# A change to a kernel

A Trainium2 kernel in raw Bass. Each change is traced through the code before it is run; then its result is given, and at the end why.

## The inputs

From the reference program:

~~~python
kernel_name = 'mk_recurrent_d2_jaxref_r4_be57a7'
~~~

The reference program's inputs, by name, type and shape:

~~~text
L0_attn_x: float32 [2, 2048, 256]
L0_attn_Wq: float32 [256, 256]
L0_attn_Wk: float32 [256, 256]
L0_attn_Wv: float32 [256, 256]
L0_attn_Wo: float32 [256, 256]
L0_ffn_router_w: float32 [256, 8]
L0_ffn_w1: float32 [8, 256, 1024]
L0_ffn_w2: float32 [8, 1024, 256]
L1_attn_W_qkv: float32 [256, 3072]
L1_attn_W_out: float32 [1024, 256]
L1_ffn_Wr: float32 [8, 256]
L1_ffn_We: float32 [8, 256, 256]
~~~

## The kernel

This version passes the check below. Parts that the changes do not touch are left out, as marked.

~~~python
from contextlib import ExitStack
import concourse.bass as bass
from concourse import mybir
F32 = mybir.dt.float32
BF16 = mybir.dt.bfloat16
F32R = mybir.dt.float32r
U32 = mybir.dt.uint32
I32 = mybir.dt.int32
ALU = mybir.AluOpType
ACT = mybir.ActivationFunctionType
X = mybir.AxisListType.X
P = 128
B, S, D = 2, 2048, 256
T = B * S
NT = T // P
CH = 512
TC = CH // P
NC = T // CH
KD = D // P
E = 8
# ... lines 21 to 25 left out
HD = D // H
F = 1024
FT = F // P
CAP0 = T // E
# ... lines 30 to 34 left out
QR = 6 * HD
MR = QR + 3
PARTS = ((0, 0), (0, 1), (1, 0))
DH = 64
J = H * DH
CAP1 = int(S * 2 / E * 1.5) + 1
def wait(eng, sem, value):
    if isinstance(value, int) and value <= 0:
        return
    eng.wait_ge(sem, value)
# ... lines 45 to 50 left out
class Chain:
    def __init__(self, eng, sem):
        self.eng, self.sem, self.base, self.k = eng, sem, 0, 0
    def link(self, ins):
        self.k += 1
        ins.then_inc(self.sem, 1)
        self.eng.wait_ge(self.sem, self.base + self.k)
# ... lines 58 to 66 left out
def build_constants(nc, keep):
    with ExitStack() as ctx:
# ... lines 69 to 72 left out
        def _(pool):
            ch = Chain(pool, pool_step)
            ch.link(pool.memset(keep["identity"][:, :], 0.0))
            ch.link(pool.affine_select(out=keep["identity"][:, :], in_=keep["identity"][:, :], compare_op=ALU.not_equal,
                                       fill=1.0, base=0, pattern=[[-1, P]], channel_multiplier=1))
            ch.link(pool.tensor_copy(keep["identity16"][:, :], keep["identity"][:, :]))
            ch.link(pool.memset(keep["ones16"][:, :], 1.0))
            ch.link(pool.affine_select(out=keep["before16"][:, :], in_=keep["ones16"][:, :], compare_op=ALU.is_gt,
                                       fill=0.0, base=0, pattern=[[1, P]], channel_multiplier=-1))
            ch.link(pool.memset(keep["zero16"][:, :], 0.0))
            ch.link(pool.affine_select(out=keep["mask_qk"][:, :], in_=keep["zero16"][:, :], compare_op=ALU.is_ge,
                                       fill=NEG, base=0, pattern=[[-1, P]], channel_multiplier=1))
            ch.link(pool.iota(keep["expert"][:, :, :], pattern=[[1, E], [0, NT]], base=0, channel_multiplier=0,
                              allow_small_or_imprecise_dtypes=True))
            ch.link(pool.iota(keep["expert8"][:, :, :], pattern=[[1, E], [0, NT]], base=E, channel_multiplier=0,
# ... lines 88 to 92 left out
def first_max(vec, ch, keep, logits, out_max, equal, first, onehot):
    ch.link(vec.tensor_reduce(out_max, logits.rearrange("p e t -> p t e"), X, ALU.max))
    ch.link(vec.tensor_tensor(equal, logits, out_max.unsqueeze(1).to_broadcast([P, E, NT]), ALU.is_equal))
    ch.link(vec.scalar_tensor_tensor(out=equal, in0=equal, scalar=-float(E), in1=keep["expert8"][:, :, :],
                                     op0=ALU.mult, op1=ALU.add))
    ch.link(vec.tensor_reduce(first, equal.rearrange("p e t -> p t e"), X, ALU.min))
    ch.link(vec.tensor_tensor(onehot, keep["expert"][:, :, :], first.unsqueeze(1).to_broadcast([P, E, NT]), ALU.is_equal))
def places(vec, ch, keep, running, tile_before, tile_total, total, scanned, place):
# ... lines 101 to 104 left out
    ch.link(vec.tensor_tensor(scanned, scanned, total, ALU.subtract))
# ... lines 106 to 119 left out
def low_part(eng, low, src, high):
    return eng.tensor_tensor(low, src, high.bitcast(F32), ALU.subtract)
# ... lines 122 to 126 left out
        ch.link(vec.scalar_tensor_tensor(out=half, in0=out, scalar=-0.5, in1=out, op0=ALU.mult, op1=ALU.mult))
        ch.link(vec.tensor_tensor(half, half, value, ALU.mult))
        ch.link(vec.scalar_tensor_tensor(out=out, in0=half, scalar=1.5, in1=out, op0=ALU.add, op1=ALU.mult))
ROOT_STEPS = 12
NORM_STEPS = ROOT_STEPS + 3
def layer_norm(vec, ch, src, dst, stats, mv, var, half, rstd, spare, before_write):
    for t in range(TC):
        ins = vec.bn_stats(stats[:, t, :], src[:, t, :])
# ... lines 135 to 137 left out
        ins = vec.bn_aggr(mv[:, t, :], stats[:, t, :])
# ... lines 139 to 142 left out
    for t in range(TC):
        ins = vec.tensor_scalar(dst[:, t, :], src[:, t, :], mv[:, t, 0:1], rstd[:, t:t + 1], ALU.subtract, ALU.mult)
    return ins
def stage_project(nc, io, keep, dram, early):
    with ExitStack() as ctx:
# ... lines 148 to 165 left out
        pst = [st.ps(f"pst{k}", [P, CH]) for k in range(KD)]
# ... lines 167 to 183 left out
        def _(pool):
# ... lines 185 to 187 left out
            ch.link(pool.memset(early.kb[QR:MR, :, :], 1.0))
# ... lines 189 to 236 left out
        def _(vec):
# ... lines 238 to 246 left out
            def normalise(c, n, u):
# ... lines 248 to 251 left out
                ch.base, ch.k = NORM_STEPS * c, 0
                layer_norm(vec, ch, xin[:, u, :, :], xn[:, u, :, :], stats[:, u, :, :], mv[:, u, :, :], var[:, u, :],
                           half[:, u, :], rstd[:, u, :], spare[:, :], before_write).then_inc(xn_ready, 1)
            def front(c, n, u):
                vec.wait_ge(high_ready, c + 1)
                wait(vec, v_ready, TC * ago(c))
                for k in range(KD):
                    ins = vec.tensor_tensor(xnt[u][1][:, k, :], pst[k][:, :], xnt[u][0][:, k, :].bitcast(F32), ALU.subtract)
# ... lines 260 to 262 left out
            def back(c, n, u):
                def rest_of(m):
                    wait(vec, parts_ready, 4 * (c - 1) + m + 1)
                    vec.wait_ge(first_part, 4 * c + m + 1)
                    vec.scalar_tensor_tensor(out=rest[:, m, :], in0=psq[m][:, :], scalar=HD ** -0.5 if m < 2 else 1.0,
                                             in1=parts[:, u, m, 0, :], op0=ALU.mult, op1=ALU.subtract).then_inc(rest_ready, 1)
                def third(m):
                    vec.wait_ge(second_part, 4 * c + m + 1)
                    vec.tensor_tensor(parts[:, u, m, 2, :], rest[:, m, :], parts[:, u, m, 1, :], ALU.subtract
# ... lines 272 to 280 left out
        def _(act):
            def front(c, n, u):
                act.wait_ge(turned, c + 1)
                wait(act, v_ready, TC * ago(c))
                act.copy(xnt[u][0][:, 0, :], pst[0][:, :])
                act.copy(xnt[u][0][:, 1, :], pst[1][:, :]).then_inc(high_ready, 1)
            def back(c, n, u):
# ... lines 288 to 292 left out
                def second(m):
                    act.wait_ge(rest_ready, 4 * c + m + 1)
                    act.copy(parts[:, u, m, 1, :], rest[:, m, :]).then_inc(second_part, 1)
                def take_v(t):
# ... lines 297 to 299 left out
                    act.copy(vout[:, u, t, :], psv[t % 2][:, 0:D])
                    act.copy(logits[:, :, bass.ds(c * TC + t, 1)].rearrange("p e t -> p (e t)"),
# ... lines 302 to 310 left out
        def _(pe):
            def product(bank, stationary, moving):
                pairs = [(k, a, b) for k in range(KD) for a, b in ((0, 0), (1, 0), (0, 1))]
                for n, (k, a, b) in enumerate(pairs):
                    ins = pe.matmul(bank, stationary(a, k), moving(b, k), start=(n == 0), stop=(n == len(pairs) - 1))
                return ins
            def front(c, n, u):
                pe.wait_ge(xn_ready, c + 1)
                wait(pe, xnt_ready, c)
                for t in range(TC):
                    for k in range(KD):
                        ins = pe.transpose(pst[k][:, t * P:(t + 1) * P], xn[:, u, t, k * P:(k + 1) * P],
                                           keep["identity"][:, :])
# ... lines 324 to 343 left out
def attention_plan():
# ... lines 345 to 366 left out
    steps, late, found, routed = [], [], 0, 0
# ... lines 368 to 370 left out
    def advance(done, turn_later):
        nonlocal found, routed
        while found < wanted(done) * whole:
# ... lines 374 to 379 left out
            steps.append(u)
            if u[0] == "A":
                found += cost(u[2:])
                if u[1] >= ROUTE_AT and routed < ROUTE_STEPS:
                    steps.append(("RT", routed))
# ... lines 385 to 387 left out
    for n, (g, c, j) in enumerate(pairs):
        for h in range(GH):
            steps.append(("S", g, c, j, h))
# ... lines 391 to 394 left out
            while late and late[0][1] <= 0:
                steps.append(late.pop(0)[0])
        if n:
            pg, pc, pj = pairs[n - 1]
            steps.append(("PV", pg, pc, pj))
            if pj == TC * (pc + 1) - 1:
                steps.append(("COPY", pg, pc))
                late.append([("O", pg, pc), 6])
    g, c, j = pairs[-1]
    steps += [u for u, _ in late] + [("PV", g, c, j), ("COPY", g, c), ("O", g, c)]
    plan, r = [], 0
    for s in steps:
# ... lines 407 to 409 left out
RING = 3
# ... lines 411 to 434 left out
def stage_attention(nc, io, keep, dram, early):
# ... lines 436 to 442 left out
    with ExitStack() as ctx:
# ... lines 444 to 471 left out
        s_ready, exp_done, pv_done = st.sem("s_ready"), st.sem("exp_done"), st.sem("pv_done")
# ... lines 473 to 482 left out
        def _(pool):
# ... lines 484 to 486 left out
            ch.link(pool.memset(kb[1][QR:MR, :, :], 1.0))
# ... lines 488 to 498 left out
            for s, r in plan:
# ... lines 500 to 511 left out
                if s[0] == "S" and s[4] % 2 == 1:
                    _, g, c, j, h = s
                    if j >= TC * c:
# ... lines 515 to 517 left out
                        pool.affine_select(out=seen, in_=seen, compare_op=ALU.is_ge, fill=0.0, base=0,
# ... lines 519 to 522 left out
        def _(sp):
            def load(g):
                load_group(sp, dram, qa, kb, v_rows, g, loaded[g % 2], v_loaded[g % 2])
            def store_rows(g, c, r):
                sp.wait_ge(ring_taken, r + 1)
                for part in range(3):
                    sp.dma_start(qa[g % 2][QR + part:QR + part + 1, c, :, :].rearrange("o h (i q) -> o (h i) q", q=P),
# ... lines 530 to 544 left out
        def _(pe):
            def a_step(s, r):
# ... lines 547 to 549 left out
                u, bank = g % 2, ring[r % RING]
                wait(pe, ring_taken, r + 1 - RING)
                ins = pe.matmul(bank[:, 0:keys], qa[u][0:QR, i // TC, h, (i % TC) * P:(i % TC + 1) * P],
                                kb[u][0:QR, h, k * CH:k * CH + keys], start=True, stop=not diagonal)
                if diagonal:
                    ins = pe.matmul(bank[:, keys - P:keys], keep["identity16"][:, :], keep["mask_qk"][:, :],
# ... lines 556 to 560 left out
            for s, r in plan:
# ... lines 562 to 580 left out
                elif s[0] == "S":
# ... lines 582 to 596 left out
                    if e == 1:
                        ins.then_inc(s_ready, 1)
                        idx += 1
                elif s[0] == "PV":
# ... lines 601 to 619 left out
                elif s[0] == "O":
                    pe.wait_ge(sums_copied, QC * s[1] + s[2] + 1)
                    wait(pe, ring_taken, r + 1 - RING)
                    for t in range(TC):
                        ins = pe.transpose(ring[r % RING][:, t * P:(t + 1) * P], sums[:, t * P:(t + 1) * P],
                                           keep["identity"][:, :])
                    ins.then_inc(ring_full, 1)
        @block.scalar
        def _(act):
# ... lines 629 to 636 left out
            for s, r in plan:
# ... lines 638 to 642 left out
                elif s[0] == "S" and s[4] % 2 == 1:
                    _, g, c, j, h = s
                    lo = max(0, j - TC * c) * P
                    act.wait_ge(s_ready, idx + 1)
# ... lines 647 to 649 left out
                elif s[0] == "PV":
                    pv += 1
                elif s[0] == "COPY":
# ... lines 653 to 655 left out
                    act.copy(sums[:, :], acc[:, :]).then_inc(sums_copied, 1)
# ... lines 657 to 661 left out
        def _(vec):
# ... lines 663 to 665 left out
            den, kept, chosen, clipped, slot = (small[:, k, :] for k in range(5))
# ... lines 667 to 669 left out
            def route(n, r):
                if n == 0:
                    ch.link(vec.tensor_reduce(top[:, :], L.rearrange(by_tile), X, ALU.max))
# ... lines 673 to 677 left out
                elif n == 3:
                    ch.link(vec.tensor_reduce(first[:, :], equal.rearrange(by_tile), X, ALU.min))
                elif n == 4:
                    ch.link(vec.tensor_tensor(onehot, keep["expert"][:, :, :], spread(first[:, :]), ALU.is_equal))
                elif n == 5:
                    vec.tensor_copy(onehot16[:, :, :], onehot).then_inc(onehot_ready, 1)
                    vec.tensor_tensor(shifted, L, spread(top[:, :]), ALU.subtract).then_inc(shifted_ready, 1)
# ... lines 685 to 692 left out
                elif n == 8:
                    ch.link(vec.tensor_tensor(scanned, scanned, total, ALU.subtract))
# ... lines 695 to 698 left out
                elif n == 11:
                    ch.link(vec.tensor_reduce(chosen, place.rearrange(by_tile), X, ALU.add))
                elif n == 12:
                    vec.wait_ge(exp_ready, 1)
                    ch.link(vec.tensor_reduce(den, expd.rearrange(by_tile), X, ALU.add))
# ... lines 704 to 711 left out
                elif n == 17:
                    ch.link(vec.scalar_tensor_tensor(out=slot, in0=first[:, :], scalar=float(CAP0), in1=clipped,
                                                     op0=ALU.mult, op1=ALU.add))
                elif n == 18:
                    ch.link(vec.tensor_copy(keep["slot_get"][:, :], slot))
                elif n == 19:
                    ch.link(vec.scalar_tensor_tensor(out=clipped, in0=kept, scalar=-SKIP, in1=slot,
# ... lines 719 to 723 left out
            for s, r in plan:
                bank = ring[r % RING]
                if s[0] == "A":
# ... lines 727 to 729 left out
                    vec.tensor_reduce(best[:, i // TC, h * TC + i % TC, k:k + 1], bank[:, 0:keys], X, ALU.max
                                      ).then_inc(ring_taken, 1)
                elif s[0] == "M":
                    c = s[2]
                    vec.wait_ge(ring_taken, r)
                    ch.link(vec.tensor_reduce(neg[:, :], best[:, c, :, 0:c + 1], X, ALU.max, negate=True))
                    ch.link(vec.tensor_copy(neg_parts[:, 0, :], neg[:, :]))
                    ch.link(vec.tensor_tensor(neg_rest[:, :], neg[:, :], neg_parts[:, 0, :], ALU.subtract))
                    ch.link(vec.tensor_copy(neg_parts[:, 1, :], neg_rest[:, :]))
                    vec.tensor_tensor(neg_parts[:, 2, :], neg_rest[:, :], neg_parts[:, 1, :], ALU.subtract
                                      ).then_inc(m_split, 1)
                elif s[0] == "MT":
# ... lines 742 to 744 left out
                    vec.tensor_copy(neg_rows[:, c % 2, :], bank[0:3 * GH * TC, 0:P // 2].bitcast(BF16)).then_inc(ring_taken, 1)
                elif s[0] == "RT":
                    route(s[1], r)
                elif s[0] == "O":
                    _, g, c = s
                    vec.wait_ge(ring_full, r + 1)
                    t4 = bank[:, :].rearrange("p (t h x) -> p t h x", t=TC, h=GH)
# ... lines 752 to 756 left out
def stage_experts(nc, io, keep, dram):
    ST = CAP0 // P
    PIECES = 2 * KD
    with ExitStack() as ctx:
# ... lines 761 to 770 left out
        pst = [st.ps(f"pst{k}", [P, CAP0]) for k in range(KD)]
# ... lines 772 to 775 left out
        turned, turn_high, rows_ready = st.sem("turned"), st.sem("turn_high"), st.sem("rows_ready")
# ... lines 777 to 788 left out
        def weight_piece(u, m):
            if m < KD:
                return w1[u][:, m, :], w1_r[u][0][:, m, :], w1_r[u][1][:, m, :]
            some = slice((m - KD) * FT // KD, (m - KD + 1) * FT // KD)
            return w2[u][:, some, :], w2_r[u][0][:, some, :], w2_r[u][1][:, some, :]
        def low_piece(eng, e, u, m, ready):
            src, high, low = weight_piece(u, m)
            eng.wait_ge(w_high, PIECES * e + m + 1)
            eng.tensor_tensor(low, src, high.bitcast(F32), ALU.subtract).then_inc(ready, 1)
# ... lines 798 to 821 left out
        def _(pe):
            def turn(e, u, landed_count):
                pe.wait_ge(landed[u], landed_count)
                wait(pe, rows_ready, e)
                for t in range(ST):
                    for k in range(KD):
                        ins = pe.transpose(pst[k][:, t * P:(t + 1) * P], rows[:, u, t, k * P:(k + 1) * P],
                                           keep["identity"][:, :])
                ins.then_inc(turned, 1)
            turn(0, 0, 48)
            for e, u, i, last in experts(pe):
# ... lines 833 to 844 left out
                if not last:
                    turn(e + 1, 1 - u, 48 * (i + 1 + u))
# ... lines 847 to 857 left out
        def _(act):
            def high_piece(u, m):
                src, high, _ = weight_piece(u, m)
                act.copy(high, src).then_inc(w_high, 1)
            def high_rows(e, u):
                act.wait_ge(turned, e + 1)
                wait(act, h_ready, FT * (e - 1))
                act.copy(rows_r[u][0][:, 0, :], pst[0][:, :])
                act.copy(rows_r[u][0][:, 1, :], pst[1][:, :]).then_inc(turn_high, 1)
# ... lines 867 to 869 left out
            for e, u, i, last in experts(act):
                for f in range(FT):
# ... lines 872 to 877 left out
                    act.copy(hidden[u][0][:, f, :], gelu[:, f % 4, :]).then_inc(h_high, 1)
# ... lines 879 to 888 left out
        def _(vec):
            def low_rows(e, u):
                vec.wait_ge(turn_high, e + 1)
                for k in range(KD):
                    ins = vec.tensor_tensor(rows_r[u][1][:, k, :], pst[k][:, :], rows_r[u][0][:, k, :].bitcast(F32),
                                            ALU.subtract)
# ... lines 895 to 898 left out
            for e, u, i, last in experts(vec):
                for f in range(FT):
                    vec.wait_ge(h_high, FT * e + f + 1)
                    vec.tensor_tensor(hidden[u][1][:, f, :], gelu[:, f % 4, :], hidden[u][0][:, f, :].bitcast(F32),
                                      ALU.subtract).then_inc(hidden_ready, 1)
# ... lines 904 to 910 left out
def stage_join(nc, io, keep, dram):
    with ExitStack() as ctx:
# ... lines 913 to 934 left out
        pst = [st.ps(f"pst{k}", [P, CH]) for k in range(KD)]
# ... lines 936 to 939 left out
        EARLY = 6
        piece = st.sb("piece", [P, EARLY, J])
        pieces = []
        for k in range(KD):
            for n in range(3):
                at = slice(n * J, (n + 1) * J)
                pieces.append((io["w_qkv"][k * P:(k + 1) * P, at], *(keep["wqkv"][r][:, k, at] for r in range(2))))
            for n in range(E * D // J):
                es = slice(n * J // D, (n + 1) * J // D)
# ... lines 949 to 956 left out
        o_turned, ot_ready, s_ready, silu_ready = (st.sem("o_turned"), st.sem("ot_ready"), st.sem("s_ready"),
# ... lines 958 to 972 left out
        def _(sp):
# ... lines 974 to 983 left out
            def load_piece(m):
                into = piece[:, m % EARLY, :]
                if len(pieces[m][0].shape) == 3:
                    into = into.rearrange("p (e d) -> p e d", d=D)
                if m >= EARLY:
                    sp.wait_ge(piece_ready, m - EARLY + 1)
                sp.dma_start(into, pieces[m][0]).then_inc(piece_landed[m % EARLY], 16)
# ... lines 991 to 1025 left out
        def _(pe):
# ... lines 1027 to 1035 left out
            def front(c, n, u):
                pe.wait_ge(in_landed[u], 32 * (n + 1))
                wait(pe, ot_ready, c)
                for t in range(TC):
                    for k in range(KD):
                        ins = pe.transpose(pst[k][:, t * P:(t + 1) * P], oin[:, u, t, k * P:(k + 1) * P],
                                           keep["identity"][:, :])
# ... lines 1043 to 1051 left out
                ins.then_inc(s_ready, 1)
            def back(c, n, u):
                pe.wait_ge(xn_ready, c + 1)
                wait(pe, xnt_ready, c)
                for t in range(TC):
                    for k in range(KD):
                        ins = pe.transpose(psx[k][:, t * P:(t + 1) * P], xn[:, u, t, k * P:(k + 1) * P],
                                           keep["identity"][:, :])
# ... lines 1060 to 1068 left out
        def _(act):
            def high_piece(m):
                act.wait_ge(piece_landed[m % EARLY], 16 * (m // EARLY + 1))
                act.copy(pieces[m][1], piece[:, m % EARLY, :]).then_inc(piece_high, 1)
            def take_logits(c):
                act.wait_ge(l_ready, c + 1)
                act.copy(logits[:, :, bass.ds(c * TC, TC)].rearrange("p e t -> p t e"), psl[:, :, :]).then_inc(l_taken, 1)
            def front(c, n, u):
                act.wait_ge(o_turned, c + 1)
                wait(act, s_ready, ago(c))
                act.copy(ot[:, u, 0, :], pst[0][:, :])
                act.copy(ot[:, u, 1, :], pst[1][:, :]).then_inc(ot_ready, 1)
# ... lines 1081 to 1088 left out
            def back(c, n, u):
                act.wait_ge(x_turned, c + 1)
                wait(act, xnt_stored[u], 16 * n)
                act.copy(xnt[:, u, 0, :], psx[0][:, :])
                act.copy(xnt[:, u, 1, :], psx[1][:, :]).then_inc(xnt_ready, 1)
# ... lines 1094 to 1105 left out
        def _(vec):
            ch = Chain(vec, dve_step)
            def front(c, n, u):
                ch.base, ch.k = NORM_STEPS * c, 0
                vec.wait_ge(s_ready, c + 1)
# ... lines 1111 to 1124 left out
            ch.base, ch.k = NORM_STEPS * NC, 0
# ... lines 1126 to 1131 left out
            ch.link(vec.tensor_tensor(b["both"], b["onehot0"], b["onehot1"], ALU.add))
            vec.tensor_copy(both16[:, :, :], b["both"]).then_inc(onehot_ready, 1)
            vec.tensor_tensor(s["gap"], s["top1"], s["top0"], ALU.subtract).then_inc(gap_ready, 1)
            vec.wait_ge(ratio_ready, 1)
            ch.link(vec.tensor_scalar(s["den"], s["ratio"], 1.0, None, ALU.add))
            ch.link(vec.reciprocal(s["w0"], s["den"]))
            ch.link(vec.tensor_tensor(s["w1"], s["ratio"], s["w0"], ALU.mult))
            vec.wait_ge(counted, 1)
            places(vec, ch, keep, "running1", psc[:, 0, :], psc[:, 1, :], b["total"], b["scanned"], b["place"])
            ch.link(vec.tensor_scalar(b["fits"], b["place"], float(CAP1), None, ALU.is_lt))
            for w, oh in (("w0", "onehot0"), ("w1", "onehot1")):
                ch.link(vec.tensor_tensor(b[oh], b[oh], s[w].unsqueeze(1).to_broadcast([P, E, NT]), ALU.mult))
            ch.link(vec.tensor_tensor(b["both"], b["onehot0"], b["onehot1"], ALU.add))
# ... lines 1145 to 1151 stand in the diff
    for p in range(PAIRS):
        steps.append(("S", p))
        if p >= 1:
            steps.append(("N", p - 1))
        steps += fillers[p]
        if p >= 3:
# ... lines 1158 to 1165 stand in the diff
        return "act"
    if s[0] == "E":
        return "dve"
    if s[0] == "T":
        return "act"
    return "dve"
class Uses:
    def __init__(self, kinds, ahead, steps):
        self.kinds = kinds
        self.ahead = ahead
        self.every = [s for s in steps if s[0] in kinds]
        assert len(ahead) % 2 == 0 and len(self.every) % 2 == 0
    def emptied(self, who, t):
        return sum(emptier(s) == who for s in self.ahead) + t * sum(emptier(s) == who for s in self.every)
    def filled(self, t):
        return len(self.ahead) + t * len(self.every)
    def within(self, order, n, who=None):
        mine = [s for s in order if s[0] in self.kinds][:n]
        return len([s for s in mine if who is None or emptier(s) == who])
    def index(self, order, step):
        return [s for s in order if s[0] in self.kinds].index(step)
# ... lines 1187 to 1195 stand in the diff
        rope = st.sb("rope", [P, 2, 3, DH // 2])
        masks = st.sb("masks", [P, 4, P])
        xnt = st.sb("xnt", [P, 2, KD, P])
        xr = [st.sb(f"xr{r}", [P, 2, KD, P], F32R) for r in range(2)]
        x1 = st.sb("x1", [P, 2, D])
        raw = st.sb("raw", [P, 2, J])
        rot = st.sb("rot", [P, 2, J])
        crossed = st.sb("crossed", [P, 2, J])
        v = [st.sb(f"v{k}", [P, J]) for k in range(3)]
        qs = st.sb("qs", [P, PAIRS, 2, P], F32R)
        ks = st.sb("ks", [P, PAIRS, 2, 2, P], F32R)
        kl = st.sb("kl", [P, PAIRS, 2, 2, P], F32R)
        top = st.sb("top", [P, 2, PAIRS])
        rows = st.sb("rows", [P, 2, PAIRS])
        inv = st.sb("inv", [P, 2, PAIRS])
        probs = st.sb("probs", [P, 4, 2, 2 * P])
        pt = st.sb("pt", [P, 2, 4, P])
        ot = st.sb("ot", [P, PAIRS, P])
# ... lines 1214 to 1218 left out
        pst = [st.ps(f"pst{k}", [P, 4, P]) for k in range(2)]
# ... lines 1220 to 1222 left out
        x_high, x_ready, turn_high = st.sem("x_high"), st.sem("x_ready"), st.sem("turn_high")
# ... lines 1224 to 1226 left out
        work_ready, s_ready, t_ready = st.sem("work_ready"), st.sem("s_ready"), st.sem("t_ready")
        work_taken = {w: st.sem("work_taken_" + w) for w in ("act", "dve")}
        turn_taken = {w: st.sem("turn_taken_" + w) for w in ("act", "dve")}
# ... lines 1230 to 1232 left out
        q_rotated, k_rotated = st.sem("q_rotated"), st.sem("k_rotated")
# ... lines 1234 to 1239 left out
        def tiles(eng):
            for t in range(NT):
                yield t, t % 2, t // 2, steps if t < NT - 2 else (ending_steps, last_steps)[t % 2]
# ... lines 1243 to 1245 left out
        def heads(ap):
            return ap.rearrange("p (h s x) -> p h s x", s=2, x=DH // 2)
        wide = [P, H, DH // 2]
        def rotary(eng, r, n, table):
# ... lines 1250 to 1254 left out
            half = slice((n % 2) * J // 2, (n % 2 + 1) * J // 2)
            if n < 4:
                return eng.tensor_tensor(rot[:, r, half].rearrange("p (h x) -> p h x", x=DH // 2),
                                         src[:, half].rearrange("p (h x) -> p h x", x=DH // 2),
                                         cos.unsqueeze(1).to_broadcast([P, H, DH // 2]), ALU.mult)
            return eng.tensor_tensor(rot[:, r, half], rot[:, r, half], crossed[:, r, half], ALU.add)
        @block.sync
        def _(sp):
            def load_x(at, u):
                sp.dma_start(xnt[:, u, :, :], dram["xnt1"][:, :, bass.ds(at, P)].rearrange("k p n -> p k n")
                             ).then_inc(xt_landed[u], 16)
            def load_rope(at, u):
                sp.dma_start(rope[:, u, :, :], io["rope"][bass.ds(at, P), :, :]).then_inc(rope_landed[u], 16)
            for u in range(2):
                load_x(u * P, u)
                load_rope(u * P, u)
            for t, u, i, order in tiles(sp):
                at = snap(sp, t * P)
                if not (isinstance(t, int) and t >= NT - 2):
# ... lines 1274 to 1281 stand in the diff
            for u in range(2):
                sp.wait_ge(stored[u], 16 * (NT // 2))
        @block.gpsimd
        def _(pool):
            ch = Chain(pool, pool_step)
            def low_rows(tile, u):
                pool.wait_ge(x_high, tile + 1)
                pool.tensor_tensor(xr[1][:, u, :, :], xnt[:, u, :, :], xr[0][:, u, :, :].bitcast(F32), ALU.subtract
                                   ).then_inc(x_ready, 1)
            def rotate(n, t, taken, table, landed):
# ... lines 1292 to 1301 stand in the diff
            low_rows(0, 0)
            ch.link(pool.memset(masks[:, 0:3, :], 0.0))
            for own in (0, 2):
                ch.link(pool.affine_select(out=masks[:, own, :], in_=masks[:, own, :], compare_op=ALU.is_ge, fill=FAR, base=0,
                                           pattern=[[-1, P]], channel_multiplier=1))
            ch.link(pool.affine_select(out=masks[:, 1, :], in_=masks[:, 1, :], compare_op=ALU.is_ge, fill=FAR, base=0,
                                       pattern=[[1, P]], channel_multiplier=-1))
            ch.link(pool.memset(masks[:, 3, :], FAR))
            pool.memset(v[2][:, :], 0.0).then_inc(pool_set, 1)
            low_rows(1, 1)
            pool.wait_ge(pool_set, 1)
            for n in range(6):
# ... lines 1314 to 1320 stand in the diff
                        wait(pool, inv_ready, PAIRS * t + p + 1)
                        pool.tensor_tensor(probs[:, p % 4, :, :], probs[:, p % 4, :, :],
                                           inv[:, :, p:p + 1].to_broadcast([P, 2, 2 * P]), ALU.mult).then_inc(p_ready, 1)
                    elif s[0] == "KR":
                        rotate(s[1], t, work.emptied("act", t) + 4, 1 - u, 16 * (i + 1 + u))
                    elif s[0] == "X":
                        low_rows(t + 2, u)
        @block.tensor
        def _(pe):
            def bank_free(use, taken, order, t, n):
                if n < 2:
                    for who in ("act", "dve"):
                        wait(pe, taken[who], use.emptied(who, t))
                else:
                    before = [s for s in order if s[0] in use.kinds][n - 2]
                    who = emptier(before)
                    wait(pe, taken[who], use.emptied(who, t) + use.within(order, n - 1, who))
            def widths(bank, src, moving):
                pairs = [(k, a, b) for k in range(KD) for a, b in PARTS]
                for m, (k, a, b) in enumerate(pairs):
                    ins = pe.matmul(psw[bank][:, :], xr[a][:, src, k, :], moving(b, k),
                                    start=(m == 0), stop=(m == len(pairs) - 1))
                return ins
# ... lines 1344 to 1361 stand in the diff
                w = r = 0
# ... lines 1363 to 1371 stand in the diff
                            ins = pe.matmul(pss[p % 2][:, e, :], qs[:, p, e, :], kl[:, p, e, :, :], start=False, stop=True)
                        ins.then_inc(s_ready, 1)
                    elif s[0] == "W":
                        bank_free(work, work_taken, order, t, w)
                        if s[1] == 0:
                            pe.wait_ge(x_ready, t + 2)
                        project(s[1], w % 2, 1 - u)
                        w += 1
                    elif s[0] == "E":
                        bank_free(work, work_taken, order, t, w)
                        widths(w % 2, u, lambda r, k: we[r][:, k, 2 * s[1]:2 * s[1] + 2, :]).then_inc(work_ready, 1)
                        w += 1
                    elif s[0] == "T":
                        p = s[1]
                        wait(pe, p_ready, PAIRS * t + p + 1)
                        bank_free(turns, turn_taken, order, t, r)
                        for e in range(2):
                            for slot in range(2):
                                ins = pe.transpose(pst[r % 2][:, 2 * e + slot, :], probs[:, p % 4, e, slot * P:(slot + 1) * P],
                                                   keep["identity"][:, :])
                        ins.then_inc(t_ready, 1)
# ... lines 1393 to 1399 stand in the diff
                        n = turns.index(order, ("T", p))
                        who = emptier(("T", p))
                        wait(pe, turn_taken[who], turns.emptied(who, t) + turns.within(order, n + 1, who))
                        if p == 0:
                            pe.wait_ge(work_taken["act"], work.emptied("act", t))
                            wait(pe, ot_ready, 2 * t)
                        if p == 4:
                            wait(pe, ot_ready, 2 * t + 1)
                        for slot in range(2):
                            values = v[(t if slot == u else t - 1) % 3]
                            for e in range(2):
                                h = 2 * p + e
                                ins = pe.matmul(pso[e * DH:(e + 1) * DH, p % 4, :], values[:, h * DH:(h + 1) * DH],
                                                pt[:, p % 2, 2 * e + slot, :], start=(slot == 0), stop=(slot == 1))
                        ins.then_inc(pv_done, 1)
                    elif s[0] == "OUT":
                        wait(pe, out_ready, t)
                        for p in range(PAIRS):
                            if p % 4 == 0:
                                wait(pe, ot_ready, 2 * t + p // 4 + 1)
                            ins = pe.matmul(psy[:, :], ot[:, p, :], wout[:, p, :], start=(p == 0), stop=(p == PAIRS - 1))
                        ins.then_inc(y_ready, 1)
        @block.scalar
        def _(act):
            def take_work(n, t, filled, bank):
# ... lines 1425 to 1448 stand in the diff
                act.copy(xr[0][:, u, :, :], xnt[:, u, :, :]).then_inc(x_high, 1)
            for u in range(2):
                high_rows(u, u, 16)
# ... lines 1452 to 1459 stand in the diff
                act.dma_start(x1[:, u, :], dram["x1"][bass.ds(t * P, P), :]).then_inc(x1_landed[u], 16)
                w = r = 0
                for s in order:
                    if s[0] == "S":
                        p = s[1]
                        if p == 0:
                            wait(act, inv_ready, PAIRS * t)
                        act.wait_ge(top_ready, PAIRS * t + p + 1)
                        wait(act, t_ready, turns.filled(t) + (turns.index(order, ("T", p - 4)) + 1 if p >= 4 else 0))
                        for e in range(2):
                            ins = act.activation(probs[:, p % 4, e, :], pss[p % 2][:, e, :], ACT.Exp, bias=top[:, e, p:p + 1],
                                                 scale=-1.0, accum_out=rows[:, e, p:p + 1])
                        ins.then_inc(exp_ready, 1)
                    elif s[0] == "W":
                        take_work(s[1], t, work.filled(t) + w + 1, w % 2)
                        w += 1
                    elif s[0] == "E":
                        w += 1
                    elif s[0] in ("T", "R"):
                        if s[0] == "T":
                            wait(act, t_ready, turns.filled(t) + r + 1)
# ... lines 1481 to 1487 stand in the diff
                        high_rows(t + 2, u, 16 * (i + 2))
                    elif s[0] == "PV" and s[1] % 4 == 3:
                        half = s[1] // 4
                        wait(act, pv_done, PAIRS * t + s[1] + 1)
                        if half == 0:
                            wait(act, y_ready, t)
                        act.copy(ot[:, 4 * half:4 * half + 4, :], pso[:, :, :]).then_inc(ot_ready, 1)
                    elif s[0] == "G":
                        act.wait_ge(work_taken["dve"], work.emptied("dve", t + 1))
                        wait(act, out_ready, t)
                        act.activation(sig[:, :], y[:, :], ACT.Exp, scale=-1.0).then_inc(sig_ready, 1)
        @block.vector
        def _(vec):
            ch = Chain(vec, dve_step)
            for two in range(0, PAIRS, 2):
                vec.tensor_copy(ks[:, two:two + 2, :, 1, :], keep["zero"][:, :])
            for one in range(PAIRS):
                ins = vec.tensor_copy(kl[:, one, :, :, :], keep["zero"][:, :])
            ins.then_inc(keys_cleared, 1)
            vec.wait_ge(keys_cleared, 1)
            vec.wait_ge(pool_set, 1)
            def rotate(n, t, taken, table, landed):
# ... lines 1510 to 1540 stand in the diff
                for s in order:
                    if s[0] == "S":
                        p = s[1]
                        vec.wait_ge(s_ready, PAIRS * t + p + 1)
                        for e in range(2):
                            scores = pss[p % 2][:, e, :]
                            ins = vec.tensor_tensor_reduce(out=scores, in0=scores, in1=mask_of(t), scale=1.0, scalar=HIGHEST,
                                                           op0=ALU.add, op1=ALU.min, accum_out=top[:, e, p:p + 1])
                        ins.then_inc(top_ready, 1)
                    elif s[0] == "N":
                        p = s[1]
                        if p == 0:
                            wait(vec, p_ready, PAIRS * t)
                        wait(vec, exp_ready, PAIRS * t + p + 1)
                        vec.reciprocal(inv[:, :, p], rows[:, :, p]).then_inc(inv_ready, 1)
                    elif s[0] == "QR":
                        rotate(s[1], t, work.emptied("act", t) + 2, 1 - u, 16 * (i + 1 + u))
                    elif s[0] == "W":
                        w += 1
                    elif s[0] == "E":
                        n = s[1]
                        vec.wait_ge(work_ready, work.filled(t) + w + 1)
                        if n == 0:
                            wait(vec, out_ready, t)
                        for e in range(2):
                            weight = keep["coef"][:, bass.ds(t, 1), 2 * n + e:2 * n + e + 1].rearrange("p t e -> p (t e)")
                            part = psw[w % 2][:, e * D:(e + 1) * D]
                            if n == 0 and e == 0:
                                ins = vec.tensor_scalar(y[:, :], part, weight, None, ALU.mult)
                            else:
                                ins = vec.scalar_tensor_tensor(out=y[:, :], in0=part, scalar=weight, in1=y[:, :],
                                                               op0=ALU.mult, op1=ALU.add)
                            if e == 0:
                                ch.link(ins)
                        ins.then_inc(work_taken["dve"], 1)
                        w += 1
# ... lines 1577 to 1583 stand in the diff
                        ch.link(vec.tensor_scalar(sig[:, :], sig[:, :], 1.0, None, ALU.add))
                        ch.link(vec.reciprocal(sig[:, :], sig[:, :]))
                        ch.link(vec.tensor_tensor(sig[:, :], sig[:, :], y[:, :], ALU.mult))
                    elif s[0] == "OUT":
                        wait(vec, y_ready, t + 1)
                        wait(vec, stored[u], 16 * i)
                        ins = vec.tensor_tensor(res[:, u, :], psy[:, :], sig[:, :], ALU.mult)
                        ins.then_inc(res_step, 1)
                        vec.wait_ge(res_step, t + 1)
                        vec.wait_ge(x1_landed[u], 16 * (i + 1))
                        vec.tensor_tensor(res[:, u, :], res[:, u, :], x1[:, u, :], ALU.add).then_inc(out_ready, 1)
def make_program(nc, io, out, upto=7):
    dram = {
        "qk_parts": nc.dram_tensor("qk_parts", [2, 3, D, T], BF16).ap(),
        "v": nc.dram_tensor("v_rows", [T, D], F32).ap(),
        "expert_in": nc.dram_tensor("expert_in", [E * CAP0, D], F32).ap(),
        "expert_out": nc.dram_tensor("expert_out", [E * CAP0, D], F32).ap(),
        "attn0": nc.dram_tensor("attn0", [T, D], F32).ap(),
        "xnt1": nc.dram_tensor("xnt1", [KD, P, T], F32).ap(),
        "x1": nc.dram_tensor("x1", [T, D], F32).ap(),
    }
    with ExitStack() as ctx:
        st = Stage(nc, ctx)
        keep = {
            "identity": st.sb("identity", [P, P]),
# ... lines 1609 to 1634 left out
        keep["wout"] = st.sb("wout", [P, PAIRS, D])
# ... lines 1636 to 1640 left out
def declare(nc, inputs):
    import numpy as np
    def turned(a):
        return np.ascontiguousarray(np.asarray(a).T)
# ... lines 1645 to 1658 left out
def tables():
    import numpy as np
    inv_freq = (1.0 / np.power(np.float32(10000.0), np.arange(0, DH, 2, dtype=np.float32) / np.float32(DH))).astype(np.float32)
    angles = (np.arange(T) % S)[:, None] * inv_freq.astype(np.float64)[None, :]
# ... lines 1663 to 1672 left out
~~~

## The check

Each version is built for the chip and then run in the instruction-level simulator with its race detector on. The run must end, and the outputs must be finite and agree with the reference within bounds. A version can fail by a data race, a semaphore race, a deadlock, NaN or inf, wrong values, a read of memory that it has not written, or a refusal by the build. The simulator fills memory that was never written with NaN and refuses most reads of bytes that still belong to an earlier tile.

## Change 1, to the kernel above

~~~diff
--- before.py
+++ after.py
@@ -1145,7 +1145,7 @@
             ch.link(vec.tensor_tensor(keep["coef"][:, :, :].rearrange("p t e -> p e t"), b["both"], b["fits"], ALU.mult))
 PAIRS = H // 2
 def window_steps():
-    fillers = {0: [("W", 0)], 1: [("W", 1)], 2: [("W", 2)], 3: [("W", 3), ("QR", 0)],
+    fillers = {0: [("W", 0)], 1: [("R", 2), ("W", 1)], 2: [("R", 3), ("W", 2)], 3: [("W", 3), ("QR", 0)],
                4: [("W", 4), ("QR", 1), ("QR", 2), ("KR", 0)], 5: [("W", 5), ("QR", 3), ("QR", 4), ("KR", 1), ("KR", 2)],
                6: [("E", 0), ("QR", 5), ("KR", 3)], 7: [("E", 1), ("KR", 4), ("KR", 5)]}
     steps = []
@@ -1158,8 +1158,8 @@
             steps.append(("T", p - 3))
         if p >= 4:
             steps.append(("PV", p - 4))
-    steps += [("N", 7), ("R", 0), ("E", 2), ("T", 5), ("PV", 4), ("R", 1), ("T", 6), ("E", 3), ("PV", 5), ("T", 7), ("R", 2),
-              ("PV", 6), ("X",), ("R", 3), ("PV", 7), ("G",), ("OUT",)]
+    steps += [("N", 7), ("R", 0), ("E", 2), ("T", 5), ("PV", 4), ("R", 1), ("T", 6), ("E", 3), ("PV", 5), ("T", 7),
+              ("PV", 6), ("X",), ("PV", 7), ("G",), ("OUT",)]
     return steps
 def emptier(s):
     if s[0] == "W":
@@ -1187,9 +1187,9 @@
 def stage_windows(nc, io, keep, dram, out):
     steps = window_steps()
     ending_steps = [s for s in steps if s[0] != "X"]
-    last_steps = [s for s in ending_steps if s[0] not in ("W", "QR", "KR", "R")]
+    last_steps = [s for s in ending_steps if s[0] not in ("W", "QR", "KR") and s not in (("R", 0), ("R", 1))]
     work = Uses(("W", "E"), [("W", n) for n in range(6)], steps)
-    turns = Uses(("T", "R"), [("R", n) for n in range(4)], steps)
+    turns = Uses(("T", "R"), [("R", n) for n in range(2)], steps)
     with ExitStack() as ctx:
         st = Stage(nc, ctx, "w_")
         wqkv, we, wout = keep["wqkv"], keep["we"], keep["wout"]
@@ -1274,8 +1274,8 @@
                     ahead = snap(sp, (t + 2) * P)
                     sp.wait_ge(x_ready, t + 1)
                     load_x(ahead, u)
-                    sp.wait_ge(q_rotated, t + 1)
-                    sp.wait_ge(k_rotated, t + 1)
+                    sp.wait_ge(q_rotated, 2 * (t + 1))
+                    sp.wait_ge(k_rotated, 2 * (t + 1))
                     load_rope(ahead, u)
                 sp.wait_ge(out_ready, t + 1)
                 sp.dma_start(out_rows[bass.ds(at, P), :], res[:, u, :]).then_inc(stored[u], 16)
@@ -1292,10 +1292,10 @@
                 if n == 0:
                     pool.wait_ge(rope_landed[table], landed)
                     wait(pool, work_taken["act"], taken)
-                    wait(pool, t_ready, turns.filled(t))
-                    wait(pool, k_rotated, t + 1)
+                    wait(pool, t_ready, turns.filled(t) + 2)
+                    wait(pool, k_rotated, 2 * (t + 1))
                 ins = rotary(pool, 1, n, table)
-                if n < 5:
+                if n < 4:
                     ch.link(ins)
                 else:
                     ins.then_inc(k_rotated, 1)
@@ -1314,7 +1314,7 @@
                 rotate(n, -1, 4, 0, 16)
             start = ch.k
             for t, u, i, order in tiles(pool):
-                ch.base, ch.k = start + t * 5, 0
+                ch.base, ch.k = start + t * 4, 0
                 for s in order:
                     if s[0] == "N":
                         p = s[1]
@@ -1344,18 +1344,16 @@
             def project(n, bank, src):
                 widths(bank, src, lambda r, k: wqkv[r][:, k, n * CH:(n + 1) * CH]).then_inc(work_ready, 1)
             def turn(n, bank, tile):
-                pe.wait_ge(q_rotated if n < 2 else k_rotated, tile + 1)
+                pe.wait_ge((q_rotated, k_rotated)[n % 2], 2 * tile + n // 2 + 1)
                 for j in range(4):
-                    pair = 4 * (n % 2) + j
-                    ins = pe.transpose(pst[bank][:, j, :], rot[:, n // 2, pair * P:(pair + 1) * P], keep["identity"][:, :])
+                    pair = 4 * (n // 2) + j
+                    ins = pe.transpose(pst[bank][:, j, :], rot[:, n % 2, pair * P:(pair + 1) * P], keep["identity"][:, :])
                 ins.then_inc(t_ready, 1)
             pe.wait_ge(x_ready, 1)
             for n in range(6):
                 wait(pe, work_taken["act"], n - 1)
                 project(n, n % 2, 0)
-            for n in range(4):
-                if n >= 2:
-                    pe.wait_ge(turn_taken["dve"], n - 1)
+            for n in range(2):
                 turn(n, n % 2, 0)
             pe.wait_ge(pool_set, 1)
             for t, u, i, order in tiles(pe):
@@ -1363,9 +1361,8 @@
                 for s in order:
                     if s[0] == "S":
                         p = s[1]
-                        if p == 0:
-                            for who in ("act", "dve"):
-                                wait(pe, turn_taken[who], turns.emptied(who, t))
+                        if p % 4 == 0:
+                            pe.wait_ge(turn_taken["dve"], 4 * t + 2 * (p // 4) + 2)
                         wait(pe, exp_ready, PAIRS * t + max(p - 1, 0))
                         for e in range(2):
                             pe.matmul(pss[p % 2][:, e, :], qs[:, p, e, :], ks[:, p, e, :, :], start=True, stop=False)
@@ -1393,7 +1390,7 @@
                         r += 1
                     elif s[0] == "R":
                         bank_free(turns, turn_taken, order, t, r)
-                        turn(s[1], r % 2, t + 1)
+                        turn(s[1], r % 2, t + 1 if s[1] < 2 else t)
                         r += 1
                     elif s[0] == "PV":
                         p = s[1]
@@ -1425,24 +1422,21 @@
                 act.wait_ge(work_ready, filled)
                 half = slice((n % 2) * CH, (n % 2 + 1) * CH)
                 if n < 4:
-                    wait(act, (q_rotated, k_rotated)[n // 2], t + 1)
+                    wait(act, (q_rotated, k_rotated)[n // 2], 2 * (t + 1))
                     into = raw[:, n // 2, half]
                 else:
                     wait(act, pv_done, PAIRS * t)
                     into = v[(t + 1) % 3][:, half]
                 act.activation(into, psw[bank][:, :], ACT.Copy, scale=-DH ** -0.5 if n < 2 else 1.0
                                ).then_inc(work_taken["act"], 1)
-            def high_turned(n, t, filled, bank, into):
-                wait(act, t_ready, filled)
-                wait(act, s_ready, PAIRS * (t + 1))
-                four = slice(4 * (n % 2), 4 * (n % 2) + 4)
-                heads2 = [slice(e * DH, (e + 1) * DH) for e in range(2)]
+            def high_turned(n, tile, filled, bank):
+                act.wait_ge(t_ready, filled)
+                wait(act, s_ready, PAIRS * tile if n >= 2 else PAIRS * (tile - 1) + PAIRS // 2)
+                four = slice(4 * (n // 2), 4 * (n // 2) + 4)
                 for e in range(2):
-                    if n < 2:
-                        ins = act.copy(qs[heads2[e], four, e, :], pst[bank][heads2[e], :, :])
-                    else:
-                        act.copy(ks[heads2[1 - e], four, e, into, :], pst[bank][heads2[e], :, :])
-                        ins = act.copy(ks[heads2[e], four, e, into, :], pst[bank][heads2[e], :, :])
+                    head = slice(e * DH, (e + 1) * DH)
+                    into = ks[head, four, e, tile % 2, :] if n % 2 else qs[head, four, e, :]
+                    ins = act.copy(into, pst[bank][head, :, :])
                 ins.then_inc(turn_high, 1)
             def high_rows(tile, u, landed):
                 act.wait_ge(xt_landed[u], landed)
@@ -1452,8 +1446,8 @@
             for n in range(6):
                 take_work(n, -1, n + 1, n % 2)
             act.wait_ge(keys_cleared, 1)
-            for n in range(4):
-                high_turned(n, -1, n + 1, n % 2, 0)
+            for n in range(2):
+                high_turned(n, 0, n + 1, n % 2)
             act.wait_ge(pool_set, 1)
             for t, u, i, order in tiles(act):
                 wait(act, out_ready, t - 1)
@@ -1481,7 +1475,7 @@
                             wait(act, pv_done, PAIRS * t + max(s[1] - 1, 0))
                             act.copy(pt[:, s[1] % 2, :, :], pst[r % 2][:, :, :]).then_inc(turn_taken["act"], 1)
                         elif s[0] == "R":
-                            high_turned(s[1], t, turns.filled(t) + r + 1, r % 2, 1 - u)
+                            high_turned(s[1], t + 1 if s[1] < 2 else t, turns.filled(t) + r + 1, r % 2)
                         r += 1
                     elif s[0] == "X":
                         act.wait_ge(work_ready, work.filled(t + 1))
@@ -1510,31 +1504,34 @@
                 if n == 0:
                     vec.wait_ge(rope_landed[table], landed)
                     wait(vec, work_taken["act"], taken)
-                    wait(vec, t_ready, turns.filled(t))
-                    wait(vec, q_rotated, t + 1)
+                    wait(vec, t_ready, turns.filled(t) + 2)
+                    wait(vec, q_rotated, 2 * (t + 1))
                 ins = rotary(vec, 0, n, table)
-                if n < 5:
+                if n < 4:
                     ch.link(ins)
                 else:
                     ins.then_inc(q_rotated, 1)
-            def low_turned(n, t, count, bank, into):
-                wait(vec, turn_high, count)
-                four = slice(4 * (n % 2), 4 * (n % 2) + 4)
+            def low_turned(n, tile, bank):
+                four, slot = slice(4 * (n // 2), 4 * (n // 2) + 4), tile % 2
+                vec.wait_ge(turn_high, 4 * tile + n + 1)
+                if n % 2:
+                    for e in range(2):
+                        vec.tensor_copy(ks[(1 - e) * DH:(2 - e) * DH, four, e, slot, :], ks[e * DH:(e + 1) * DH, four, e, slot, :])
                 for e in range(2):
                     head, other = slice(e * DH, (e + 1) * DH), slice((1 - e) * DH, (2 - e) * DH)
-                    if n < 2:
+                    if n % 2 == 0:
                         ins = vec.tensor_tensor(qs[other, four, e, :], pst[bank][head, :, :],
                                                 qs[head, four, e, :].bitcast(F32), ALU.subtract)
                     else:
-                        ins = vec.tensor_tensor(kl[head, four, e, into, :], pst[bank][head, :, :],
-                                                ks[head, four, e, into, :].bitcast(F32), ALU.subtract)
+                        ins = vec.tensor_tensor(kl[head, four, e, slot, :], pst[bank][head, :, :],
+                                                ks[head, four, e, slot, :].bitcast(F32), ALU.subtract)
                 ins.then_inc(turn_taken["dve"], 1)
             for n in range(6):
                 rotate(n, -1, 2, 0, 16)
-            for n in range(4):
-                low_turned(n, -1, n + 1, n % 2, 0)
+            for n in range(2):
+                low_turned(n, 0, n % 2)
             start = ch.k
-            per_tile = 5 + 4 + 3
+            per_tile = 4 + 4 + 3
             for t, u, i, order in tiles(vec):
                 ch.base, ch.k = start + t * per_tile, 0
                 w = r = 0
@@ -1577,7 +1574,7 @@
                         vec.wait_ge(work_taken["dve"], work.emptied("dve", t) + n + 1)
                     elif s[0] in ("T", "R"):
                         if s[0] == "R":
-                            low_turned(s[1], t, 4 * (t + 1) + s[1] + 1, r % 2, 1 - u)
+                            low_turned(s[1], t + 1 if s[1] < 2 else t, r % 2)
                         r += 1
                     elif s[0] == "G":
                         vec.wait_ge(sig_ready, t + 1)
~~~

### Trace

1. The hunks, in order.
   - `window_steps`: ("R",2) moves to filler 1, ("R",3) to filler 2; both leave the tail.
   - `last_steps` keeps R2 and R3; `turns` has 2 ahead entries, not 4.
   - sync: the rope reload waits for `2 * (t + 1)` on both rotated semaphores.
   - pool `rotate`: `t_ready` threshold +2, `k_rotated` doubled, links only for n < 4, chain base `t * 4`.
   - PE `turn`: n % 2 chooses q or k, n // 2 the half; prologue does two turns; S waits at p 0 and 4; R2/R3 use tile t.
   - act: `take_work` thresholds; `high_turned` rewritten, without the cross-half ks copy.
   - vector: `rotate` likewise; `low_turned` gains a ks-to-ks `tensor_copy`; `per_tile` 11.

2. Turn order per tile. S0 W0; S1 N0 R2 W1; S2 N1 R3 W2; S3 N2 W3 QR0 T0; up to T4 at p = 7; then R0, T5, R1, T6, T7. Turn indices: R2=0, R3=1, T0..T4=2..6, R0=7, T5=8, R1=9, T6=10, T7=11. Twelve per tile, two ahead: both even, so the assert holds and banks start at 0 every tile. `filled(t)` is 2+12t; `emptied("dve",t)` is 2+4t and `emptied("act",t)` is 8t, since `emptier` gives act for T and dve otherwise.

3. Can a bank of `pst` be overwritten early? R2 and R3 have n < 2 and wait for both full totals. T0 waits for R2's dve count, 3+4t. R0 waits for T3, T5 for T4, R1 for R0, T6 for T5, T7 for R1. Each predecessor is two indices back and hence the same bank. The prologue's two turns use banks 0 and 1, empty at that time; tile 0's R2 waits for dve 2, which closes the removed prologue wait.

4. Rotated counts. n = 4 and n = 5 each add 1, so prologue gives 2 and tile t brings the total to 2(t+2). `turn` waits for `2 * tile + n // 2 + 1`: R0/R1 with tile t+1 need 2t+3, the n = 4 add; R2/R3 with tile t need 2t+2, finished in the previous tile. Does n = 4 finish the columns that half 0 needs? The add covers `rot[:, r, half]` with half 0 = the first J/2 columns, which are pairs 0 to 3 at `pair * P`. Links after n = 0..3 complete all products first. Dropping the link after n = 4 is harmless: n = 5 touches the other half. Both increments come from one engine; the Trainium skill's PSUM page gives the ScalarE, VectorE and GpSimd queues as strict FIFO, and n = 5 cannot complete on every Q7 core ahead of n = 4 since each core works in order.

5. Rewriting `rot`. Tile t's QR0/KR0 write the next tile's data while tile t's second half is turned late. `turns.filled(t) + 2` is exactly R2 and R3 transposed. For t = -1 it is -8 and is skipped. QR0 at p = 3 and KR0 at p = 4 follow R3 on PE, so PE does not need them to reach it. `take_work` waiting for 2(t+1) protects `raw`; the sync wait at the same value protects rope slot u.

6. Chain arithmetic. Vector prologue links 4, then 4 rotate + 4 E (e == 0) + 3 G = 11 per tile. Pool links 4 per tile. Both bases match. The last tile lacks rotates, but nothing follows it.

7. `turn_high` counting. Prologue 2; tile t adds R2, R3, R0, R1. `4 * tile + n + 1`: R2 of t gives 4t+3, R3 4t+4, R0 of t+1 4t+5, R1 4t+6, equal to actual order. For tile 31, R2 is 127 and R3 128.

8. S readiness. p = 0 needs dve 4t+2: at t = 0 the prologue's two, at t = 1 six = 2+4, all of tile 0. p = 4 needs 4t+4, which is R2 and R3 of t. These cover qs, ks and kl, because `low_turned` follows `turn_high`. The removed act wait at p = 0 guarded no buffer that S writes; `pst` use is still guarded by R2's `bank_free`, and PV keeps its own `turn_taken` wait.

9. Overwriting qs, ks, kl. R2/R3 write pairs 4 to 7 of tile t; `s_ready >= 8t` means every S of t-1 is finished. Slot t % 2 held t-2, whose last readers are in tile t-1. R0/R1 write pairs 0 to 3 of t+1 after `8t + 4`, i.e. S0..S3 of t. In the prologue -4 is skipped. The vector writes come behind `turn_high`, so inherit this order. Slot 1 for tile 0 is the zero fill, issued on vector before its first `turn_taken`; act's first ks write is after `keys_cleared`.

10. Question: does the new vector copy supply the missing cross half, and can the subtract read bytes it changes? The copy for e writes `ks[(1 - e) half, four, e]` from `ks[e half, four, e]`, the value act formerly copied twice. The subtract reads `ks[head e, four, e]`, which no copy writes, so no same-engine read-after-write needs a semaphore. Shapes are 64 × 4 × 128 on both sides, SBUF to SBUF, F32R output as in the existing zero fill. The single input is no two-SBUF-input instruction for the Vector hang model. The final increment sits on the last subtract of a strict-FIFO queue, after the copies.

11. The math. qs carries high in its own half and low in the other; ks carries high in both; kl carries low in its own half, zero elsewhere. This yields high·high + low·high + high·low, as formerly. Slot `tile % 2` equals the former `1 - u` for t+1.

12. Deadlock. PE: S1, R2, W1, S2, R3, ..., S4. Act: S1, R2, W1. Vector: S1, N0, R2. R2 on PE needs only previous-tile counts; act then vector empty it; S4 needs vector's R3, which precedes vector's S3. Vector QR0 needs R3 on PE and act's W1, both earlier. In the tail, T7 on PE waits for vector's R1, which waits for act's R1, after T5; act T5 needs four PV completions, T7 needs six, both issued earlier on PE. No cycle appears. `last_steps` has no W and no R0/R1, so tile 31 turns only R2, R3 and T; `index` and `within` use that order.

13. Weighing. The riskiest new access is the second-half turn of tile t during its own score steps; it is closed by `turns.filled(t) + 2` for `rot` and by `4 * t + 2 * (p // 4) + 2` for S4. The new ks copy is closed by `turn_high` and disjoint halves. Left-out rotary lines are bounded by the links on n < 4. The forecast is a pass.

Verdict before the run: it passes the check (chance of passing: 89 in 100).

### Result

The version passed the check.

## Why change 1 passed

A near version failed with a data race:

~~~text
PsumBankConflict: PSUM bank conflict (core 0): Activation READ(w_pst1) and the earlier DVE READ(w_pst1) both use PSUM bank 5, partitions 0-31, and nothing orders them: the earlier instruction is DVE instruction #2247 and engine Activation is only synchronized with DVE instructions through #2243.
Prior Instruction I-30278 : DVE TensorCopy wait:S[w_t_ready]>=2 out=[dt.float32r@w_ks_set+262144:[[4096, 64], [512, 4], [1, 128]]] in=[dt.float32@w_pst1_set:[[512, 64], [1, 512]]] 
Current Instruction I-26958 : ACT TensorCopy wait:S[w_t_ready]>=2 out=[dt.float32r@w_ks_set:[[4096, 64], [512, 4], [1, 128]]] in=[dt.float32@w_pst1_set:[[512, 64], [1, 512]]] 
~~~

From that version to this one:

~~~diff
--- before.py
+++ after.py
@@ -1512,12 +1512,10 @@
                 else:
                     ins.then_inc(q_rotated, 1)
-            def low_turned(n, tile, filled, bank):
+            def low_turned(n, tile, bank):
                 four, slot = slice(4 * (n // 2), 4 * (n // 2) + 4), tile % 2
+                vec.wait_ge(turn_high, 4 * tile + n + 1)
                 if n % 2:
-                    vec.wait_ge(t_ready, filled)
-                    wait(vec, s_ready, PAIRS * tile if n >= 2 else PAIRS * (tile - 1) + PAIRS // 2)
                     for e in range(2):
-                        vec.tensor_copy(ks[(1 - e) * DH:(2 - e) * DH, four, e, slot, :], pst[bank][e * DH:(e + 1) * DH, :, :])
-                vec.wait_ge(turn_high, 4 * tile + n + 1)
+                        vec.tensor_copy(ks[(1 - e) * DH:(2 - e) * DH, four, e, slot, :], ks[e * DH:(e + 1) * DH, four, e, slot, :])
                 for e in range(2):
                     head, other = slice(e * DH, (e + 1) * DH), slice((1 - e) * DH, (2 - e) * DH)
@@ -1532,5 +1530,5 @@
                 rotate(n, -1, 2, 0, 16)
             for n in range(2):
-                low_turned(n, 0, n + 1, n % 2)
+                low_turned(n, 0, n % 2)
             start = ch.k
             per_tile = 4 + 4 + 3
@@ -1577,5 +1575,5 @@
                     elif s[0] in ("T", "R"):
                         if s[0] == "R":
-                            low_turned(s[1], t + 1 if s[1] < 2 else t, turns.filled(t) + r + 1, r % 2)
+                            low_turned(s[1], t + 1 if s[1] < 2 else t, r % 2)
                         r += 1
                     elif s[0] == "G":
~~~

The new `low_turned` could most easily break where Activation and DVE both take a turned bank of `pst`. In `high_turned`, Activation reads `pst[bank][head, :, :]` after `t_ready`. DVE must also read that bank for the low parts, and must now also fill the cross half of `ks`.

In the version that passed, `vec.wait_ge(turn_high, 4 * tile + n + 1)` comes first. The increment to `turn_high` sits on Activation's last read of the bank. The cross half is then copied from `ks[e * DH:(e + 1) * DH, four, e, slot, :]`, which is SBUF, and only the later subtracts read `pst`.

The near version copied the cross half straight from `pst[bank]` behind `t_ready` and `s_ready`, and waited for `turn_high` only afterwards. The message names that pair: DVE TensorCopy I-30278 and ACT TensorCopy I-26958 both wait for `w_t_ready` >= 2 and both read `w_pst1`, bank 5, partitions 0-31. That is the prologue's n = 1, e = 0.

The deciding rule is in the message and in the Trainium skill's PSUM page: two engines on one bank and quadrant need an order, reads against reads included. Before the change Activation made both `ks` copies, and DVE's `wait(vec, turn_high, count)` preceded its reads.

On a chip. No chip run of this version is shown, and a pass in the simulator leaves that open.

The trace in hindsight. The forecast was right. Step 10 comes nearest to deciding it, with the copy now `ks`-to-`ks`, and step 13 closes that copy "by `turn_high` and disjoint halves".

The gap is that no step asks whether Activation and DVE may read one `pst` bank together. Step 3 tests only PE overwriting a bank early, and step 13 ranks the second-half turn of tile t during its own score steps as the riskiest access instead. The wait that closes the omitted question is quoted in step 7 for its counts only.

The pass settles, for the simulator, the doubts about turn order, semaphore counts and deadlock. Steps 4 and 5 lean on `rotary`, partly left out; step 13 admits this.

To carry over. When a copy moves from one engine to another and its source is a PSUM bank, check that the two engines' accesses to that bank and quadrant are ordered, even if both only read.
